# A change to a kernel

A Trainium2 kernel in raw Bass. Each change is traced through the code before it is run; then its result is given, and at the end why.

## The inputs

From the reference program:

~~~python
kernel_name = 'mk_seq_preln_d2_jaxref_r8_1a0a92'
~~~

The reference program's inputs, by name, type and shape:

~~~text
L0_attn_hidden_states: float32 [8, 512, 128]
L0_attn_w_q: float32 [32, 128]
L0_attn_w_k: float32 [32, 128]
L0_attn_w_v: float32 [32, 128]
L0_attn_w_o: float32 [128, 32]
L0_attn_gate: float32 [1]
L0_attn_memory: float32 [32, 32]
L0_attn_memory_norm: float32 [32]
L0_ffn_router_w: float32 [160, 128]
L0_ffn_expert_bias: float32 [160]
L0_ffn_w_gate: float32 [160, 64, 128]
L0_ffn_w_down: float32 [160, 128, 64]
L0_ffn_w_gate_shared: float32 [64, 128]
L0_ffn_w_down_shared: float32 [128, 64]
L1_attn_Wq: float32 [128, 128]
L1_attn_bq: float32 [128]
L1_attn_Wk: float32 [128, 128]
L1_attn_bk: float32 [128]
L1_attn_Wv: float32 [128, 128]
L1_attn_bv: float32 [128]
L1_attn_Wo: float32 [128, 128]
L1_attn_bo: float32 [128]
L1_ffn_w_freq_real: float32 [128, 128]
L1_ffn_w_freq_imag: float32 [128, 128]
L1_ffn_bias: float32 [128]
~~~

## The kernel

This version passes the check below. Parts that the changes do not touch are left out, as marked.

~~~python
from contextlib import ExitStack
import numpy as np
import concourse.bass as bass
from concourse import mybir
F32 = mybir.dt.float32
F16 = mybir.dt.float16
ALU = mybir.AluOpType
ACT = mybir.ActivationFunctionType
AX = mybir.AxisListType
NB, SEQ, H = 8, 512, 128
P = 128
NT = SEQ // P
DM = 32
NE, INTER = 160, 64
NP = NE // 2
NJ = NP + 1
GE = 40
NG = NE // GE
PPG = GE // 2
NH, HD = 16, 8
# ... lines 21 to 24 left out
NU = NT * NH // 2
LN_EPS, EPS, GATE_EPS = 1e-5, 1e-6, 1e-9
ROUTED_SCALE = 2.5
SAT = 16.64
BIG = 1e30
WS = 16.0
# ... lines 31 to 37 stand in the diff
PACK_D = [("cos", P), ("sin", P), ("nsin", P), ("fr", P), ("fi", P)]
def columns(pack):
    at, out = 0, {}
    for name, width in pack:
        out[name] = (at, at + width)
        at += width
    return out, at
COL_A, WIDTH_A = columns(PACK_A)
# ... lines 46 to 68 stand in the diff
    return lo, hi, lo - (P * t - HALF)
def chunk(t, c):
    if t == 0 and c == 0:
# ... lines 72 to 78 left out
def build(nc, x, pack_a, pack_b, pack_c, pack_d, w_up, w_down, out):
    with ExitStack() as ctx:
        def sb(name, shape, dt=F32):
            return ctx.enter_context(nc.sbuf_tensor(name, shape, dt))
        def sem(name):
            return ctx.enter_context(nc.semaphore(name))
# ... lines 85 to 87 left out
        side = ctx.enter_context(nc.psum_tensor("side", [P, 3, SEQ], F32))
# ... lines 89 to 95 left out
        wup = sb("wup", [P, 2, NP, P], F16)
        wdn = sb("wdn", [P, 2, NP, P], F16)
# ... lines 98 to 103 left out
        ffn = sb("ffn", [P, P])
        x2Tn = sb("x2Tn", [P, SEQ])
        x2S = sb("x2S", [P, 2, 2, SEQ], F16)
# ... lines 107 to 114 left out
        xh01, xh23 = sb("xh01", [P, NT, P]), sb("xh23", [P, NT, P])
        xh = [xh01, xh01, xh23, xh23]
        xin = sb("xin", [P, NT, P])
# ... lines 118 to 124 stand in the diff
        qk = sb("qk", [P, 8, SEQ], F16)
        qt = sb("qt", [P, 2, SEQ], F16)
# ... lines 127 to 129 left out
        cbT = sb("cbT", [DM, SEQ])
        lg, key, rep, ex = (sb(n, [P, NT, NE]) for n in ("lg", "key", "rep", "ex"))
        sel = rep
        ex1 = prob = wt = cw = ex
# ... lines 134 to 139 left out
        x2, x2b, x3, x3b = (rows[:, k] for k in range(4))
        stage = rows[:, :, :, :].rearrange("p (s a) t e -> p s (a t e)", s=2)
# ... lines 142 to 152 left out
        cxT = sb("cxT", [P, SEQ])
        x4T = cxT
        osb = sb("osb", [P, NT, P])
        s_a, s_b, s_c, s_x, s_out = sem("s_a"), sem("s_b"), sem("s_c"), sem("s_x"), sem("s_out")
        s_d = sem("s_d")
        s_w = [sem(f"s_w{k}") for k in range(2)]
        s_wr, s_wl = sem("s_wr"), sem("s_wl")
        s_gate, s_memn, s_rT, s_wds = sem("s_gate"), sem("s_memn"), sem("s_rT"), sem("s_wds")
        s_f1, s_f2, s_ffnw, s_ones = sem("s_f1"), sem("s_f2"), sem("s_ffnw"), sem("s_ones")
        s_z, s_t, s_u, s_g, s_h, s_y = (sem(n) for n in ("s_z", "s_t", "s_u", "s_g", "s_h", "s_y"))
# ... lines 163 to 169 stand in the diff
        s_rstd = [sem(f"s_rstd{n}") for n in range(4)]
        s_xh = [sem(f"s_xh{n}") for n in range(4)]
        (f_T1, f_qk0, f_v0, f_num, f_Tcomb, f_oproj, f_T2, f_router, f_cT) = (
            sem(n) for n in ("f_T1", "f_qk0", "f_v0", "f_num", "f_Tcomb", "f_oproj", "f_T2", "f_router", "f_cT"))
        (f_Ty, f_T3, f_v, f_v4, f_Tctx, f_proj, f_T4, f_ffn) = (
            sem(n) for n in ("f_Ty", "f_T3", "f_v", "f_v4", "f_Tctx", "f_proj", "f_T4", "f_ffn"))
        (s_x1T, s_low, s_elu, s_sg, s_v0, s_comb, s_cbT, s_x1, s_x2T, s_lg, s_ex, s_prob, s_wt, s_sc,
         s_parts) = (sem(n) for n in (
             "s_x1T", "s_low", "s_elu", "s_sg", "s_v0", "s_comb", "s_cbT", "s_x1", "s_x2T", "s_lg", "s_ex",
             "s_prob", "s_wt", "s_sc", "s_parts"))
        (s_x2, s_x2b, s_x3T, s_v, s_v4, s_cxT, s_x3, s_x3b, s_x4T, s_o) = (sem(n) for n in (
            "s_x2", "s_x2b", "s_x3T", "s_v", "s_v4", "s_cxT", "s_x3", "s_x3b", "s_x4T", "s_o"))
        f_AT, s_ATd, s_ATc, s_cT = sem("f_AT"), sem("s_ATd"), sem("s_ATc"), sem("s_cT")
        f_sc, s_sm, s_pr, f_pT, s_pT = sem("f_sc"), sem("s_sm"), sem("s_pr"), sem("f_pT"), sem("s_pT")
        s_pr2, s_pl = sem("s_pr2"), sem("s_pl")
        s_vr, s_vl, s_vs = sem("s_vr"), sem("s_vl"), sem("s_vs")
        f_pv, s_cx = sem("f_pv"), sem("s_cx")
# ... lines 187 to 194 left out
        def _(sp):
            def load_x(b):
                sp.wait_ge(s_x1, b)
                sp.dma_start(xin[:, :, :], xv[b]).then_inc(s_x, 16)
            load_x(0)
            sp.dma_start(pa[:, :], pack_a).then_inc(s_a, 16)
            sp.dma_start(pc[:, :], pack_c).then_inc(s_c, 16)
            sp.dma_start(pd, pack_d).then_inc(s_d, 16)
# ... lines 203 to 214 stand in the diff
            def epilogue():
                sp.wait_ge(s_o, NB)
                sp.dma_start(ov[NB - 1], osb[:, :, :]).then_inc(s_out, 16)
                sp.wait_ge(s_out, 16 * NB)
            run_batches(sp, lambda: None, iteration, epilogue)
        @block.tensor
        def _(pe):
            def transposes(bank, src):
                for t in range(NT):
                    last = pe.transpose(side[:, bank, t * P:(t + 1) * P], src(t), a["ident"])
                return last
            def setup():
# ... lines 227 to 232 left out
                pe.matmul(side[:, 1, 0:P], rT[:, 0, :], d["cos"], start=True, stop=False)
                pe.matmul(side[:, 1, 0:P], rT[:, 1, :], d["nsin"], start=False, stop=True).then_inc(s_f2, 1)
# ... lines 235 to 256 stand in the diff
                    for kt in kts:
                        at = at_cols[kt] - at_cols[kts[0]]
                        n = SEQ - kt * P
                        last = pe.matmul(side[:, bank, at:at + n], sg[:, 1, kt * P:(kt + 1) * P], sg[:, 0, kt * P:],
                                         start=True, stop=True)
                    last.then_inc(f_AT, 1)
            def l0_num(b):
# ... lines 264 to 266 left out
                for qt in range(NT):
                    for kt in range(qt + 1):
                        at = at_cols[kt] + (qt - kt) * P
# ... lines 270 to 275 left out
            def l0_Tcomb(b):
                pe.wait_ge(s_comb, b + 1)
                for t in range(NT):
                    last = pe.transpose(side[0:DM, 1, t * P:(t + 1) * P], comb[:, t, :], a["ident"])
                last.then_inc(f_Tcomb, 1)
# ... lines 281 to 301 stand in the diff
                        at = (g % 2) * SEQ + t * P
                        last = pe.transpose(bank[0:2 * GE, at:at + P],
                                            parts[:, t, g, :, :].rearrange("p k e -> p (k e)"), identh)
                    if g % 2:
                        last.then_inc(f_cT, 1)
            def l1_Ty(b, gates):
                pe.wait_ge(s_ysb, b + 1)
                pe.wait_ge(s_cT, NG // 2 * gates)
                if isinstance(b, int) and b == NB - 1:
                    pe.wait_ge(s_o, b)
                transposes(0, lambda t: ysb[:, t * P:(t + 1) * P]).then_inc(f_Ty, 1)
            def l1_T3(b):
                pe.wait_ge(s_xh[2], b + 1)
                transposes(1, lambda t: xh[2][:, t, :]).then_inc(f_T3, 1)
# ... lines 316 to 333 left out
            def scores(b, w):
# ... lines 335 to 338 left out
                else:
                    pe.wait_ge(s_sm, NU * b + w)
# ... lines 341 to 345 left out
            def turn_probs(b, w):
                t = w // (NH // 2)
                pe.wait_ge(s_pr, NU * b + w + 1)
                if w == 0:
                    pe.wait_ge(s_v4, b + 1)
                else:
                    pe.wait_ge(s_pT, NU * b + w)
# ... lines 353 to 358 left out
            def context(b, w):
                t, hp = w // (NH // 2), w % (NH // 2)
                pe.wait_ge(s_pl, NU * b + w + 1)
                if w == 0:
                    pe.wait_ge(s_vl, b + 1)
                if hp == 0 and t > 0:
                    pe.wait_ge(s_cx, NT * b + t)
# ... lines 366 to 372 left out
                last.then_inc(f_pv, 1)
            def l1_Tctx(b):
# ... lines 375 to 395 stand in the diff
                return pe.matmul(acc, w(1), v(0), start=False, stop=stop)
            def up(i, par, j, before):
                if j == 0:
                    pe.wait_ge(s_x2S, i + 1)
                if before or j >= 2:
                    pe.wait_ge(s_u, NJ * i + j - 1)
                n, w = (P, lambda k: wup[:, k, j, :]) if j < NP else (INTER, lambda k: wgs[:, k, :])
                three_passes(zp[0:n, (par + j) % 2, :], w, lambda k: x2S[:, par, k, :], True, True).then_inc(s_z, 1)
            def gates(i, par, j, before):
                if j == 0:
                    pe.wait_ge(s_cT, NG // 2 * (i + 1))
                if before or j >= 2:
                    pe.wait_ge(s_h, NJ * i + j - (1 if j >= 2 else 2))
# ... lines 409 to 411 left out
            def down(i, j):
                if j == 0:
                    pe.wait_ge(s_ysb, i)
                pe.wait_ge(s_hl, NJ * i + j + 1)
                n, w = (P, lambda k: wdn[:, k, j, :]) if j < NP else (INTER, lambda k: wds[:, k, :])
                three_passes(yp[:, :], w, lambda k: hh[0:n, j % 3, k, :], j == 0, j == NP).then_inc(s_y, 1)
# ... lines 418 to 439 left out
            def late(b, s):
                if 0 <= s - UNITS - 5 < NU:
                    context(b, s - UNITS - 5)
                if 0 <= s - UNITS < NU:
                    scores(b, s - UNITS)
            def linear(b, s, before):
                if s == T1:
                    l0_T1(b, before)
# ... lines 448 to 454 stand in the diff
                    l0_Tcomb(b)
                if s == OPROJ:
                    l0_oproj(b)
                if s == T2:
# ... lines 459 to 468 stand in the diff
                    if s < NP:
# ... lines 470 to 477 stand in the diff
                        down(i - 1, NJ - 3 + s)
                    if before:
                        late(i - 1, s)
            def prologue():
                pe.wait_ge(s_a, 16)
                pe.wait_ge(s_c, 16)
                setup()
                pe.wait_ge(s_memn, 1)
# ... lines 486 to 492 stand in the diff
                for s in range(NJ):
                    banded(NB - 1, s, NB)
                    late(NB - 1, s)
            run_batches(pe, prologue, iteration, epilogue)
        @block.scalar
        def _(act):
            def setup():
                act.wait_ge(s_a, 16)
                act.activation(sg_gate[:, 0:1], a["gate"], ACT.Exp, scale=-1.0).then_inc(s_gate, 1)
                act.wait_ge(s_f1, 1)
                act.activation(rT[:, :, :], side[:, 1:3, 0:P], ACT.Copy).then_inc(s_rT, 1)
                act.wait_ge(s_f2, 1)
                act.activation(ffn[:, :], side[:, 1, 0:P], ACT.Copy, scale=1.0 / H).then_inc(s_ffnw, 1)
# ... lines 506 to 521 stand in the diff
                        act.activation(AT[:, at_cols[kt] + P:at_cols[kt + 1]],
                                       side[:, bank, P:SEQ - kt * P], ACT.Copy).then_inc(s_ATc, 1)
                if s == TCOMB:
# ... lines 525 to 540 stand in the diff
                                       side[0:2 * GE, k, :].bitcast(F16), ACT.Copy).then_inc(s_cT, 1)
            def banded(b, s):
                w = s - UNITS
# ... lines 544 to 553 left out
                if 0 <= w - 1 < NU:
                    exps(b, w - 1)
# ... lines 556 to 562 stand in the diff
                for k in range(2):
                    last = act.activation(pr[:, w % 3, k, off:off + hi - lo], sm[:, w % 3, k, off:off + hi - lo],
                                          ACT.Exp, scale=-1.0, bias=mn[:, w % 3, k:k + 1])
                last.then_inc(s_pr, 1)
            def probs(b, w):
                t = w // (NH // 2)
                act.wait_ge(f_pT, NU * b + w + 1)
                src = side[:, 1, :].rearrange("p (k q) -> p k q", k=4)
                if w >= 2:
                    act.wait_ge(s_pl, NU * b + w - 1)
                if 0 < t < NT - 1:
                    act.activation(pT[:, w % 2, :, :], src, ACT.Copy, scale=PS).then_inc(s_pT, 1)
# ... lines 575 to 579 left out
            def rounded(i, j):
                n = P if j < NP else INTER
                act.wait_ge(s_h, NJ * i + j + 1)
# ... lines 583 to 597 stand in the diff
                        act.wait_ge(s_hl, NJ * i + s - 2)
                    act.activation(tb[0:n, s % 3, :], zp[0:n, (par + s) % 2, :], ACT.Tanh,
                                   scale=0.5 / WS).then_inc(s_t, 1)
                    if s >= 1:
# ... lines 602 to 621 stand in the diff
                act.activation(ysb[:, :], yp[:, :], ACT.Copy, scale=1.0 / WS).then_inc(s_ysb, 1)
                for s in range(NJ):
                    banded(NB - 1, s)
            run_batches(act, prologue, iteration, epilogue)
        @block.vector
        def _(dve):
# ... lines 628 to 630 left out
            def setup():
                dve.memset(va0[:, :, DM:DM + 1], 1.0).then_inc(s_ones, 1)
# ... lines 633 to 644 left out
                dve.tensor_copy(memn[:, DM:DM + 1], a["norm"][0:DM]).then_inc(s_memn, 1)
            def rest(dst, src):
                return dve.scalar_tensor_tensor(dst(1), src, WS, dst(0), ALU.mult, ALU.subtract)
            def late_setup():
                dve.wait_ge(s_b, 16)
                dve.tensor_scalar(bvs[:, :], c["bv"], WS, None, ALU.mult)
                for k in range(2):
                    last = dve.tensor_scalar(bqk_rest[:, 4 * k:4 * k + 4], c["bqk"][:, 4 * k:4 * k + 4],
                                             c["rest"][:, k:k + 1], None, ALU.mult)
# ... lines 654 to 664 stand in the diff
                for t in range(NT):
                    last = dve.bn_aggr(mv[n][:, t, :], stats[n][:, t, :])
                last.then_inc(s_var[n], 1)
            def norm_apply(n, src, b):
                dve.wait_ge(s_rstd[n], b + 1)
                for t in range(NT):
                    last = dve.tensor_scalar(xh[n][:, t, :], src[:, t, :], mv[n][:, t, 0:1], rstd[n][:, t:t + 1],
                                             ALU.subtract, ALU.mult)
# ... lines 673 to 691 stand in the diff
                        at = 2 * P if kt == 3 else 0
                        dve.tensor_tensor(AT[:, at_cols[kt]:at_cols[kt] + P], side[:, bank, at:at + P], a["causal"],
                                          ALU.mult).then_inc(s_ATd, 1)
                if s == NUM:
# ... lines 696 to 700 left out
                    for dst, lo in ((cmA, 0), (cmB, NT)):
                        link(dve.tensor_tensor(dst[:, :, :], v[:, lo:lo + NT, 0:DM],
                                               rc[:, lo:lo + NT].unsqueeze(2).to_broadcast([P, NT, DM]), ALU.mult),
                             wait=(lo == NT))
# ... lines 705 to 735 stand in the diff
                    link(dve.tensor_scalar(tot[:, 1, :], tot[:, 0, :], GATE_EPS, None, ALU.add))
                    link(dve.reciprocal(tot[:, 2, :], tot[:, 1, :]))
# ... lines 738 to 744 stand in the diff
            def banded(b, par, s):
                w = s - UNITS
# ... lines 747 to 752 stand in the diff
                    norm_apply(2, x2, b)
                if QKV <= s < QKV + 4:
                    for m, bank in ((2 * (s - QKV), 0), (2 * (s - QKV) + 1, 2)):
                        dve.wait_ge(s_qt, 8 * b + m + 1)
                        dve.scalar_tensor_tensor(qk[:, m, :], side[:, bank, :], c["bqk"][:, m:m + 1], qt[:, m % 2, :],
                                                 ALU.add, ALU.subtract).then_inc(s_qk, 1)
# ... lines 759 to 768 left out
                if 0 <= w - 3 < NU:
                    if w >= 5:
# ... lines 771 to 778 stand in the diff
                    v = side[:, 2, 0:NH * VW].rearrange("p (h k e) -> p h e k", h=NH, k=2)
                    dve.tensor_reduce(vs[:, :, :], v, AX.X, ALU.add).then_inc(s_vs, 1)
                    dve.wait_ge(s_vs, NT * b + t + 1)
# ... lines 782 to 791 stand in the diff
                    norm_apply(3, x3, b)
# ... lines 793 to 799 stand in the diff
                return dve.scalar_tensor_tensor(vf[0:n, m, :], side[0:n, bank, at:at + P], WS, bvs[0:n, :],
                                                ALU.mult, ALU.add)
            def wait_scores(b, w):
                dve.wait_ge(f_sc, NU * b + w + 1)
                if w >= 3:
                    dve.wait_ge(f_pT, NU * b + w - 2)
            def masked(b, w):
                lo, hi, off = window(w // (NH // 2))
                n = hi - lo
                for k in range(2):
                    last = dve.tensor_tensor_reduce(sm[:, w % 3, k, off:off + n],
                                                    side[:, 0, k * WIN + off:k * WIN + off + n],
                                                    c["band"][:, off:off + n], -1.0 / HD ** 0.5, 3e38, ALU.add, ALU.min,
                                                    mn[:, w % 3, k:k + 1])
                last.then_inc(s_sm, 1)
            def gated(i, j):
                dve.wait_ge(s_u, NJ * i + j + 1)
                if j < NP:
                    dve.wait_ge(s_g, NP * i + j + 1)
                    dve.tensor_tensor(tb[:, j % 3, :], gp[:, j % 2, :], tb[:, j % 3, :], ALU.mult).then_inc(s_h, 1)
# ... lines 820 to 826 stand in the diff
                    if s >= 1:
                        gated(i, s - 1)
                    elif before:
# ... lines 830 to 837 stand in the diff
                                             ALU.add, ALU.mult).then_inc(s_u, 1)
                if before:
                    dve.wait_ge(s_out, 16 * i)
# ... lines 841 to 847 stand in the diff
                for s in range(NJ):
                    if 0 <= s - UNITS < NU:
                        wait_scores(NB - 1, s - UNITS)
# ... lines 851 to 853 left out
        def _(pool):
            def rest(i, j):
                n = P if j < NP else INTER
                pool.wait_ge(s_hr, NJ * i + j + 1)
                pool.tensor_tensor(hh[0:n, j % 3, 1, :], tb[0:n, j % 3, :], hh[0:n, j % 3, 0, :],
                                   ALU.subtract).then_inc(s_hl, 1)
            def inverse_root(n, b):
                pool.wait_ge(s_var[n], b + 1)
                pool.tensor_tensor(ve[n][:, :].unsqueeze(2), mv[n][:, :, 1:2], a["eps"].unsqueeze(2), ALU.add)
                pool.drain()
                pool.tensor_tensor(rstd[n][:, :], ve[n][:, :], a["mhalf"], ALU.pow).then_inc(s_rstd[n], 1)
# ... lines 865 to 882 stand in the diff
                    pool.tensor_tensor(va[:, :, :, 1, 0:HD], heads_of(vf), va[:, :, :, 0, 0:HD],
                                       ALU.subtract).then_inc(s_vl, 1)
                w = s - UNITS - 3
# ... lines 886 to 892 stand in the diff
                    elif before:
# ... lines 894 to 905 stand in the diff
                for s in range(NJ):
                    banded(NB - 1, s)
            run_batches(pool, prologue, iteration, epilogue)
# ... lines 909 to 920 left out
def shape_constants():
# ... lines 922 to 925 left out
    rest = np.stack([part == 2, part == 1], axis=1)
# ... lines 927 to 937 left out
def kernel(L0_attn_hidden_states, L0_attn_w_q, L0_attn_w_k, L0_attn_w_v, L0_attn_w_o, L0_attn_gate, L0_attn_memory,
# ... lines 939 to 943 left out
    const, spread = shape_constants()
    rows = lambda v, n=P: np.broadcast_to(np.asarray(v)[None, :], (n, np.asarray(v).shape[0]))
    T = lambda v: np.asarray(v).T
# ... lines 947 to 953 stand in the diff
    in_b = packed(PACK_B, {
        **const, "wqk": wqk, "bqk": bqk.reshape(8, P).T, "wv": T(L1_attn_Wv), "wo": T(L1_attn_Wo),
# ... lines 956 to 971 left out
~~~

## The check

Each version is built for the chip and then run in the instruction-level simulator with its race detector on. The run must end, and the outputs must be finite and agree with the reference within bounds. A version can fail by a data race, a semaphore race, a deadlock, NaN or inf, wrong values, a read of memory that it has not written, or a refusal by the build. The simulator fills memory that was never written with NaN and refuses most reads of bytes that still belong to an earlier tile. The race detector takes semaphore waits and drains, with what follows from them, as order. Queue order serves between TensorE's matmuls and transposes, except in the row-tile case below; on another engine it does not order a compute instruction's write after an earlier compute instruction's read, whatever the distance. It also counts as data races, when nothing orders them, two engines on one PSUM bank and 32-partition quadrant, reads included; two matmuls from different row tiles of one tiling mode into one bank and quadrant; and two Pool instructions in which different Q7 cores both read or both write the same 16 partitions, the cores being counted from each operand's start partition. A wait on an engine's compute instruction covers its earlier compute instructions. Most reads of SBUF or PSUM bytes last written under another tensor's name are refused, padding included.

## Change 1, to the kernel above

~~~diff
--- before.py
+++ after.py
@@ -31,7 +31,7 @@
 GS = 1024.0
 CH = 8
 NCH = NP // CH
-PACK_A = [("ident", P), ("wq0", DM), ("wk0", DM), ("wv0", DM), ("causal", P), ("router", NE), ("ebias", 2 * NE),
+PACK_A = [("ident", P), ("wqk0", 2 * DM), ("wv0", DM), ("causal", P), ("router", NE), ("ebias", 2 * NE),
           ("gate", 1), ("mhalf", NT), ("eps", NT), ("wo0", P), ("mem", DM), ("norm", 1), ("normrow", DM)]
 PACK_B = [("wqk", 8 * P), ("wv", P), ("wo", P), ("band", WIN), ("bv", P), ("bo", P), ("fbias", P), ("bqk", 8),
           ("rest", 2), ("wgs", INTER), ("wds", P)]
@@ -46,23 +46,31 @@
 COL_B, WIDTH_B = columns(PACK_B)
 COL_D, WIDTH_D = columns(PACK_D)
 Y_BACK = 4
-LN3_B, T3, QKV = Y_BACK + 2, Y_BACK + 3, Y_BACK + 4
+LN3_A, LN3_B, T3, QKV = Y_BACK + 1, Y_BACK + 3, Y_BACK + 5, Y_BACK + 7
 UNITS = QKV + 4
 POST = UNITS + NU + 6
-PROJ, LN4_B, T4, FFN = POST + 1, POST + 3, POST + 4, POST + 5
-LN1_A, LN1_B, T1, QKV0 = POST - 9, POST - 7, POST, POST + 7
-CAUSAL, NUM, TCOMB, OPROJ = QKV0 + 3, QKV0 + 5, QKV0 + 6, QKV0 + 7
-LN2_B, T2, ROUTER = OPROJ + 2, OPROJ + 3, OPROJ + 4
-GATES = ROUTER + 6
-CT = GATES + 5
+PROJ, LN4_A, LN4_B, T4, FFN = POST + 2, POST + 3, POST + 5, POST + 12, POST + 14
+LN1_A, LN1_B, T1, QKV0 = POST - 9, POST - 7, POST, POST + 3
+CAUSAL, NUM, TCOMB, OPROJ = QKV0 + 5, QKV0 + 8, QKV0 + 10, QKV0 + 12
+LN2_A, LN2_B, T2, ROUTER = OPROJ + 1, OPROJ + 3, OPROJ + 5, OPROJ + 7
+X2S, KEEP, TOP = 2, Y_BACK + 2, UNITS + 1
+PICK, SEL, PROB, WEIGH, GATES = TOP + 2, TOP + 4, TOP + 6, TOP + 14, TOP + 16
+PARTS = GATES + 2
+CT = ROUTER + 2
+LINEAR_1, ROUTING_1 = LN1_A - 2, ROUTER - LN1_A + 2 + 1
+EARLY_SPLITS = [T1, QKV0, QKV0 + 2, QKV0 + 3, CAUSAL, CAUSAL + 1, NUM, TCOMB, OPROJ, LN2_B, T2, ROUTER]
+EARLY = len(EARLY_SPLITS)
+SPLITS = [4 + 5 * n for n in range(2 * NCH - EARLY)]
 assert CT < NJ - 1 and NJ % 3 == 0
 def run_batches(eng, prologue, iteration, epilogue):
     prologue()
-    iteration(0, 0, False, True)
-    with eng.Fori(0, NB // 2 - 1) as turn:
-        iteration(2 * turn + 1, 1, True, True)
-        iteration(2 * turn + 2, 0, True, True)
-    iteration(NB - 1, 1, True, False)
+    iteration(0, 0, False, True, True)
+    with eng.Fori(0, NB // 2 - 2) as turn:
+        iteration(2 * turn + 1, 1, True, True, True)
+        iteration(2 * turn + 2, 0, True, True, True)
+    iteration(NB - 3, 1, True, True, True)
+    iteration(NB - 2, 0, True, True, False)
+    iteration(NB - 1, 1, True, False, False)
     epilogue()
 def window(t):
     lo, hi = max(0, P * t - HALF), min(SEQ, P * t + P + HALF)
@@ -118,7 +126,7 @@
         x1 = sb("x1", [P, 2, NT, P])
         xT = sb("xT", [P, SEQ])
         x1T = x3T = xT
-        low, sg = sb("low", [DM, 2, SEQ]), sb("sg", [DM, 2, SEQ])
+        low, sg = sb("low", [2 * DM, SEQ]), sb("sg", [DM, 2, SEQ])
         elu = low
         va0 = sb("va0", [P, NT, DM + 1])
         at_cols = [0, SEQ, SEQ + 3 * P, SEQ + 5 * P, SEQ + 6 * P]
@@ -163,7 +171,7 @@
         s_hr, s_hl = sem("s_hr"), sem("s_hl")
         s_x2r, s_x2S = sem("s_x2r"), sem("s_x2S")
         f_qk, s_qt, s_qk = sem("f_qk"), sem("s_qt"), sem("s_qk")
-        s_wgr = sem("s_wgr")
+        s_wgr, s_xa = sem("s_wgr"), sem("s_xa")
         s_cw, s_p0 = sem("s_cw"), sem("s_p0")
         s_ysb = sem("s_ysb")
         s_var = [sem(f"s_var{n}") for n in range(4)]
@@ -203,12 +211,14 @@
             sp.dma_start(pb[:, :], pack_b).then_inc(s_b, 16)
             for n in range(2 * NCH):
                 k, src = n // 2, (w_up, w_down)[n % 2]
+                if n == EARLY + 2:
+                    load_x(1)
                 if n >= 2:
                     sp.wait_ge(s_wl, n - 1)
                 sp.dma_start(stage[:, n % 2, :], src[:, k * CH * P:(k + 1) * CH * P]).then_inc(s_w[n % 2], 16)
-            def iteration(i, par, before, after):
-                if after:
-                    load_x(i + 1)
+            def iteration(i, par, before, after, ahead):
+                if ahead:
+                    load_x(i + 2)
                 if before:
                     sp.wait_ge(s_o, i)
                     sp.dma_start(ov[i - 1], osb[:, :, :]).then_inc(s_out, 16)
@@ -235,22 +245,24 @@
                 pe.wait_ge(s_ffnw, 1)
             def l0_T1(b, before):
                 pe.wait_ge(s_xh[0], b + 1)
-                pe.wait_ge(s_cT, NG // 2 * b)
                 if before:
-                    pe.wait_ge(s_cx, NT * (b - 1))
+                    pe.wait_ge(s_cx, NT * (b - 2))
                 transposes(2, lambda t: xh[0][:, t, :]).then_inc(f_T1, 1)
             def l0_qkv(b, before):
                 pe.wait_ge(s_x1T, b + 1)
                 if before:
-                    pe.wait_ge(s_x4T, b - 1)
-                    pe.wait_ge(s_o, b - 1)
-                pe.matmul(side[0:DM, 0, :], a["wq0"], x1T[:, :], start=True, stop=True)
-                pe.matmul(side[0:DM, 1, :], a["wk0"], x1T[:, :], start=True, stop=True).then_inc(f_qk0, 1)
+                    pe.wait_ge(s_cxT, b - 2)
+                elif b > 0:
+                    pe.wait_ge(s_lg, b)
+                    pe.wait_ge(s_cT, NG // 2)
+                pe.matmul(side[0:2 * DM, 0, :], a["wqk0"], x1T[:, :], start=True, stop=True).then_inc(f_qk0, 1)
                 for t in range(NT):
                     last = pe.matmul(side[:, 2, t * DM:(t + 1) * DM], x1T[:, t * P:(t + 1) * P], a["wv0"],
                                      start=True, stop=True)
                 last.then_inc(f_v0, 1)
-            def l0_causal(b):
+            def l0_causal(b, before):
+                if before:
+                    pe.wait_ge(s_x3, b - 2)
                 pe.wait_ge(s_sg, b + 1)
                 pe.wait_ge(s_v0, b + 1)
                 for bank, kts in enumerate(((0,), (1,), (2, 3))):
@@ -281,21 +293,21 @@
             def l0_oproj(b):
                 pe.wait_ge(s_cbT, b + 1)
                 for t in range(NT):
-                    last = pe.matmul(side[:, 2, t * P:(t + 1) * P], cbT[:, t * P:(t + 1) * P], a["wo0"][0:DM],
+                    last = pe.matmul(side[:, 0, t * P:(t + 1) * P], cbT[:, t * P:(t + 1) * P], a["wo0"][0:DM],
                                      start=True, stop=True)
                 last.then_inc(f_oproj, 1)
             def l0_T2(b):
                 pe.wait_ge(s_xh[1], b + 1)
-                transposes(0, lambda t: xh[1][:, t, :]).then_inc(f_T2, 1)
+                transposes(1, lambda t: xh[1][:, t, :]).then_inc(f_T2, 1)
             def l0_router(b):
                 pe.wait_ge(s_x2T, b + 1)
                 for t in range(NT):
-                    last = pe.matmul(side[:, 1 + t // 2, (t % 2) * NE:(t % 2 + 1) * NE], x2Tn[:, t * P:(t + 1) * P],
+                    last = pe.matmul(side[:, t // 2, (t % 2) * NE:(t % 2 + 1) * NE], x2Tn[:, t * P:(t + 1) * P],
                                      a["router"], start=True, stop=True)
                 last.then_inc(f_router, 1)
-            def l0_cT(b):
+            def l0_cT(b, logits):
                 pe.wait_ge(s_parts, b + 1)
-                pe.wait_ge(s_lg, b + 1)
+                pe.wait_ge(s_lg, logits)
                 for g in range(NG):
                     bank = side[:, g // 2, :].bitcast(F16)
                     for t in range(NT):
@@ -375,21 +387,20 @@
                 pe.wait_ge(s_cx, NT * b + NT)
                 pe.wait_ge(s_sm, NU * b + NU)
                 transposes(0, lambda t: cx[:, t, :]).then_inc(f_Tctx, 1)
-            def project(f_sem, srcT, w):
+            def project(f_sem, bank, srcT, w):
                 for t in range(NT):
-                    last = pe.matmul(side[:, 1, t * P:(t + 1) * P], srcT[:, t * P:(t + 1) * P], w, start=True, stop=True)
+                    last = pe.matmul(side[:, bank, t * P:(t + 1) * P], srcT[:, t * P:(t + 1) * P], w, start=True, stop=True)
                 last.then_inc(f_sem, 1)
             def l1_proj(b):
                 pe.wait_ge(s_cxT, b + 1)
                 pe.wait_ge(s_pT, NU * b + NU)
-                project(f_proj, cxT, c["wo"])
+                project(f_proj, 1, cxT, c["wo"])
             def l1_T4(b):
                 pe.wait_ge(s_xh[3], b + 1)
-                transposes(0, lambda t: xh[3][:, t, :]).then_inc(f_T4, 1)
+                transposes(2, lambda t: xh[3][:, t, :]).then_inc(f_T4, 1)
             def l1_ffn(b):
                 pe.wait_ge(s_x4T, b + 1)
-                pe.wait_ge(s_x3, b + 1)
-                project(f_ffn, x4T, ffn[:, :])
+                project(f_ffn, 2, x4T, ffn[:, :])
             def three_passes(acc, w, v, start, stop):
                 pe.matmul(acc, w(0), v(0), start=start, stop=False)
                 pe.matmul(acc, w(0), v(1), start=False, stop=False)
@@ -448,7 +459,7 @@
                 if s == QKV0:
                     l0_qkv(b, before)
                 if s == CAUSAL:
-                    l0_causal(b)
+                    l0_causal(b, before)
                 if s == NUM:
                     l0_num(b)
                 if s == TCOMB:
@@ -459,10 +470,10 @@
                     l0_T2(b)
                 if s == ROUTER:
                     l0_router(b)
-                if s == CT:
-                    l0_cT(b)
-            def iteration(i, par, before, after):
-                for s in range(NJ):
+            def iteration(i, par, before, after, ahead):
+                for s in range(NJ):
+                    if not before and s == NP:
+                        pe.wait_ge(s_wds, 1)
                     if not before and s % CH == 0 and s < NP:
                         pe.wait_ge(s_wl, 2 * (s // CH) + 2)
                     up(i, par, s, before)
@@ -470,8 +481,12 @@
                         gates(i, par, s, before)
                     if before:
                         banded(i - 1, s, i + 1)
-                    if after:
-                        linear(i + 1, s, before)
+                    if not before:
+                        linear(1, s + LINEAR_1, False)
+                    if ahead:
+                        linear(i + 2, s, before)
+                    if after and s == CT:
+                        l0_cT(i + 1, i + 3 if ahead else i + 2)
                     if s >= 3:
                         down(i, s - 3)
                     elif before:
@@ -486,7 +501,7 @@
                 pe.wait_ge(s_ones, 2)
                 for s in range(NJ):
                     linear(0, s, False)
-                pe.wait_ge(s_wds, 1)
+                l0_cT(0, 1)
             def epilogue():
                 for j in range(NJ - 3, NJ):
                     down(NB - 1, j)
@@ -506,16 +521,16 @@
             def out_of_psum(dst, bank, full, value, done):
                 act.wait_ge(full, value)
                 act.activation(dst, side[:, bank, :], ACT.Copy).then_inc(done, 1)
-            def linear(b, par, s):
+            def linear(b, s):
                 if s == T1:
                     out_of_psum(x1T[:, :], 2, f_T1, b + 1, s_x1T)
                 if s == QKV0:
                     act.wait_ge(f_v0, b + 1)
                     act.activation(va0[:, :, 0:DM], side[:, 2, 0:NT * DM].rearrange("p (t e) -> p t e", t=NT),
                                    ACT.Copy).then_inc(s_v0, 1)
-                if s == QKV0 + 1:
+                if s == QKV0 + 2:
                     act.wait_ge(s_low, b + 1)
-                    act.activation(elu[:, :, :], low[:, :, :], ACT.Exp).then_inc(s_elu, 1)
+                    act.activation(elu[:, :], low[:, :], ACT.Exp).then_inc(s_elu, 1)
                 if s == CAUSAL + 1:
                     for bank, kt in enumerate((0, 1, 2)):
                         act.wait_ge(s_ATd, 4 * b + (1, 2, 4)[bank])
@@ -525,16 +540,18 @@
                     act.wait_ge(f_Tcomb, b + 1)
                     act.activation(cbT[:, :], side[0:DM, 1, :], ACT.Copy).then_inc(s_cbT, 1)
                 if s == T2:
-                    out_of_psum(x2Tn[:, :], 0, f_T2, b + 1, s_x2T)
-                    act.wait_ge(s_x2T, b + 1)
-                    act.activation(x2S[:, par, 0, :], x2Tn[:, :], ACT.Copy).then_inc(s_x2r, 1)
+                    out_of_psum(x2Tn[:, :], 1, f_T2, b + 1, s_x2T)
                 if s == ROUTER + 1:
                     act.wait_ge(s_lg, b + 1)
                     act.activation(ex[:, :, :], lg[:, :, :], ACT.Exp, scale=-1.0).then_inc(s_ex, 1)
+            def routing(b, par, s, at):
+                if s == X2S:
+                    act.wait_ge(s_x2T, b + 1)
+                    act.activation(x2S[:, par, 0, :], x2Tn[:, :], ACT.Copy).then_inc(s_x2r, 1)
                 if s == GATES + 1:
                     act.wait_ge(s_cw, b + 1)
                     act.activation(parts[:, :, :, 0, :], grouped(cw), ACT.Copy).then_inc(s_p0, 1)
-                if s == CT:
+                if at == CT:
                     for k in range(NG // 2):
                         act.wait_ge(f_cT, NG // 2 * b + k + 1)
                         act.activation(cT[0:2 * GE, par, 2 * k:2 * k + 2, :].rearrange("p g t -> p (g t)"),
@@ -556,7 +573,7 @@
                 if s == POST:
                     out_of_psum(cxT[:, :], 0, f_Tctx, b + 1, s_cxT)
                 if s == T4:
-                    out_of_psum(x4T[:, :], 0, f_T4, b + 1, s_x4T)
+                    out_of_psum(x4T[:, :], 2, f_T4, b + 1, s_x4T)
             def exps(b, w):
                 lo, hi, off = window(w // (NH // 2))
                 act.wait_ge(s_sm, NU * b + w + 1)
@@ -583,15 +600,20 @@
                 if j >= 3 or not (isinstance(i, int) and i == 0):
                     act.wait_ge(s_y, NJ * i + j - 2)
                 act.activation(hh[0:n, j % 3, 0, :], tb[0:n, j % 3, :], ACT.Copy).then_inc(s_hr, 1)
-            def iteration(i, par, before, after):
+            def iteration(i, par, before, after, ahead):
                 for s in range(NJ):
                     if s == 3 and before:
                         act.wait_ge(s_y, NJ * i)
                         act.activation(ysb[:, :], yp[:, :], ACT.Copy, scale=1.0 / WS).then_inc(s_ysb, 1)
                     if before and s > 0:
                         banded(i - 1, s - 1)
+                    if not before and s > 0:
+                        linear(1, s - 1 + LINEAR_1)
+                        split_beside(s - 1)
                     if after and s > 0:
-                        linear(i + 1, 1 - par, s - 1)
+                        routing(i + 1, 1 - par, s - 1 - (0 if before else ROUTING_1), s - 1)
+                    if ahead and s > 0:
+                        linear(i + 2, s - 1)
                     n = P if s < NP else INTER
                     act.wait_ge(s_z, NJ * i + s + 1)
                     if before or s >= 3:
@@ -602,20 +624,25 @@
                         rounded(i, s - 1)
                     elif before:
                         rounded(i - 1, NJ - 1)
-            def round_weights():
-                for n in range(2 * NCH):
-                    k, dst = n // 2, (wup, wdn)[n % 2]
-                    act.wait_ge(s_w[n % 2], 16 * (n // 2 + 1))
-                    act.activation(dst[:, 0, k * CH:(k + 1) * CH, :], stage[:, n % 2, :].rearrange(
-                        "p (j e) -> p j e", j=CH), ACT.Copy, scale=WS).then_inc(s_wr, 1)
+            def split(n):
+                k, dst = n // 2, (wup, wdn)[n % 2]
+                act.wait_ge(s_w[n % 2], 16 * (n // 2 + 1))
+                act.activation(dst[:, 0, k * CH:(k + 1) * CH, :], stage[:, n % 2, :].rearrange(
+                    "p (j e) -> p j e", j=CH), ACT.Copy, scale=WS).then_inc(s_wr, 1)
+            def split_beside(s):
+                if s in SPLITS:
+                    split(EARLY + SPLITS.index(s))
             def prologue():
                 setup()
+                for s in range(NJ):
+                    linear(0, s)
+                    if s in EARLY_SPLITS:
+                        split(EARLY_SPLITS.index(s))
+                for s in range(NJ):
+                    routing(0, 0, s, s)
                 act.wait_ge(s_b, 16)
                 act.activation(wgs[:, 0, :], c["wgs"], ACT.Copy, scale=WS)
                 act.activation(wds[:, 0, :], c["wds"][0:INTER], ACT.Copy, scale=WS).then_inc(s_wgr, 1)
-                for s in range(NJ):
-                    linear(0, 0, s)
-                round_weights()
             def epilogue():
                 rounded(NB - 1, NJ - 1)
                 act.wait_ge(s_y, NJ * NB)
@@ -654,11 +681,14 @@
                 dve.wait_ge(s_wgr, 1)
                 rest(lambda k: wgs[:, k, :], c["wgs"])
                 rest(lambda k: wds[:, k, :], c["wds"][0:INTER]).then_inc(s_wds, 1)
-                for n in range(2 * NCH):
-                    k, dst = n // 2, (wup, wdn)[n % 2]
-                    dve.wait_ge(s_wr, n + 1)
-                    rest(lambda q: dst[:, q, k * CH:(k + 1) * CH, :],
-                         stage[:, n % 2, :].rearrange("p (j e) -> p j e", j=CH)).then_inc(s_wl, 1)
+            def split(n):
+                k, dst = n // 2, (wup, wdn)[n % 2]
+                dve.wait_ge(s_wr, n + 1)
+                rest(lambda q: dst[:, q, k * CH:(k + 1) * CH, :],
+                     stage[:, n % 2, :].rearrange("p (j e) -> p j e", j=CH)).then_inc(s_wl, 1)
+            def split_beside(s):
+                if s in SPLITS:
+                    split(EARLY + SPLITS.index(s))
             def norm_stats(n, src, b):
                 for t in range(NT):
                     link(dve.bn_stats(stats[n][:, t, :], src[:, t, :]), wait=(t == NT - 1))
@@ -673,19 +703,22 @@
                 last.then_inc(s_xh[n], 1)
             def tiles(ap):
                 return ap.rearrange("p (t e) -> p t e", t=NT)
-            def linear(b, par, s):
+            def linear(b, s):
                 if s == LN1_A:
                     dve.wait_ge(s_x, 16 * b + 16)
                     norm_stats(0, xin, b)
                 if s == LN1_B:
                     norm_apply(0, xin, b)
-                if s == QKV0:
+                if s == QKV0 + 1:
                     dve.wait_ge(f_qk0, b + 1)
-                    dve.tensor_scalar(low[:, :, :], side[0:DM, 0:2, :], 0.0, None, ALU.min).then_inc(s_low, 1)
-                if s == QKV0 + 2:
+                    dve.tensor_scalar(low[:, :], side[0:2 * DM, 0, :], 0.0, None, ALU.min).then_inc(s_low, 1)
+                if s == QKV0 + 3:
                     dve.wait_ge(s_elu, b + 1)
-                    dve.scalar_tensor_tensor(sg[:, :, :], side[0:DM, 0:2, :], 0.0, elu[:, :, :], ALU.max,
-                                             ALU.add).then_inc(s_sg, 1)
+                    for n in range(2):
+                        strip = slice(n * DM, (n + 1) * DM)
+                        last = dve.scalar_tensor_tensor(sg[:, n, :], side[strip, 0, :], 0.0, elu[strip, :], ALU.max,
+                                                        ALU.add)
+                    last.then_inc(s_sg, 1)
                 if s == CAUSAL:
                     for bank, kt in ((0, 0), (1, 1), (2, 2), (2, 3)):
                         dve.wait_ge(f_AT, 3 * b + bank + 1)
@@ -705,31 +738,37 @@
                     dve.tensor_tensor(comb[:, :, :], cmA[:, :, :], cmB[:, :, :], ALU.add).then_inc(s_comb, 1)
                 if s == OPROJ:
                     dve.wait_ge(f_oproj, b + 1)
-                    dve.tensor_tensor(x1[:, par], tiles(side[:, 2, :]), xin[:, :, :], ALU.add).then_inc(s_x1, 1)
-                    dve.wait_ge(s_x1, b + 1)
-                    norm_stats(1, x1[:, par], b)
+                    dve.tensor_tensor(xin[:, :, :], tiles(side[:, 0, :]), xin[:, :, :], ALU.add).then_inc(s_xa, 1)
+                if s == LN2_A:
+                    dve.wait_ge(s_xa, b + 1)
+                    norm_stats(1, xin, b)
                 if s == LN2_B:
-                    norm_apply(1, x1[:, par], b)
-                if s == T2 + 1:
-                    dve.wait_ge(s_x2r, b + 1)
-                    dve.tensor_tensor(x2S[:, par, 1, :], x2Tn[:, :], x2S[:, par, 0, :], ALU.subtract).then_inc(s_x2S, 1)
+                    norm_apply(1, xin, b)
                 if s == ROUTER:
                     dve.wait_ge(f_router, b + 1)
-                    dve.tensor_tensor(lg[:, :, :].rearrange("p (u v) e -> p u (v e)", u=2), side[:, 1:3, 0:2 * NE],
+                    dve.tensor_tensor(lg[:, :, :].rearrange("p (u v) e -> p u (v e)", u=2), side[:, 0:2, 0:2 * NE],
                                       a["ebias"].unsqueeze(1).to_broadcast([P, 2, 2 * NE]), ALU.add).then_inc(s_lg, 1)
                     dve.wait_ge(s_lg, b + 1)
                     link(dve.tensor_scalar(key[:, :, :], lg[:, :, :], SAT, -87.0, ALU.min, ALU.max))
-                if s == ROUTER + 1:
+            def routing(b, par, s):
+                if s == KEEP:
+                    dve.tensor_copy(x1[:, par], xin[:, :, :]).then_inc(s_x1, 1)
+                if s == X2S + 1:
+                    dve.wait_ge(s_x2r, b + 1)
+                    dve.tensor_tensor(x2S[:, par, 1, :], x2Tn[:, :], x2S[:, par, 0, :], ALU.subtract).then_inc(s_x2S, 1)
+                if s == TOP:
                     for t in range(NT):
                         link(dve.max(top[:, t, :], key[:, t, :]), wait=(t == NT - 1))
-                if s == ROUTER + 2:
+                if s == PICK:
                     for t in range(NT):
                         link(dve.match_replace(rep[:, t, :], top[:, t, :], key[:, t, :], -BIG), wait=(t == NT - 1))
-                if s == ROUTER + 3:
+                if s == SEL:
                     dve.wait_ge(s_ex, b + 1)
                     dve.tensor_scalar(ex1[:, :, :], ex[:, :, :], 1.0, None, ALU.add)
                     link(dve.tensor_tensor(sel[:, :, :], rep[:, :, :], key[:, :, :], ALU.not_equal))
-                    dve.reciprocal(prob[:, :, :], ex1[:, :, :]).then_inc(s_prob, 1)
+                for t in range(NT):
+                    if s == PROB + 2 * t:
+                        dve.reciprocal(prob[:, t, :], ex1[:, t, :]).then_inc(s_prob, 1)
                 if s == GATES:
                     dve.wait_ge(s_wt, b + 1)
                     link(dve.tensor_reduce(tot[:, 0, :], wt[:, :, :], AX.X, ALU.add))
@@ -738,7 +777,7 @@
                     link(dve.tensor_scalar(tot[:, 3, :], tot[:, 2, :], GS * ROUTED_SCALE / 2 / WS, None, ALU.mult))
                     dve.tensor_tensor(cw[:, :, :], wt[:, :, :], tot[:, 3, :].unsqueeze(2).to_broadcast([P, NT, NE]),
                                       ALU.mult).then_inc(s_cw, 1)
-                if s == GATES + 2:
+                if s == PARTS:
                     dve.wait_ge(s_p0, b + 1)
                     dve.tensor_tensor(parts[:, :, :, 1, :], grouped(cw), parts[:, :, :, 0, :],
                                       ALU.subtract).then_inc(s_parts, 1)
@@ -747,6 +786,7 @@
                 if s == Y_BACK:
                     dve.wait_ge(f_Ty, b + 1)
                     dve.tensor_tensor(x2[:, :, :], tiles(side[:, 0, :]), x1[:, par], ALU.add).then_inc(s_x2, 1)
+                if s == LN3_A:
                     dve.wait_ge(s_x2, b + 1)
                     norm_stats(2, x2, b)
                 if s == LN3_B:
@@ -771,8 +811,6 @@
                         dve.wait_ge(f_pv, NU * b + w - 4)
                     dve.wait_ge(s_pT, NU * b + w - 2)
                     dve.tensor_copy(pS[:, (w - 3) % 2, 0], pT[:, (w - 3) % 2]).then_inc(s_pr2, 1)
-                if 0 <= w < NU:
-                    masked(b, w)
                 if w >= 5 and (w - 5) % (NH // 2) == NH // 2 - 1 and w - 5 < NU:
                     t = (w - 5) // (NH // 2)
                     dve.wait_ge(f_pv, NU * b + (t + 1) * NH // 2)
@@ -782,10 +820,13 @@
                     link(dve.reciprocal(rd[:, :].unsqueeze(2), vs[:, :, HD:HD + 1]))
                     dve.tensor_tensor(cx[:, t, :].rearrange("p (h e) -> p h e", h=NH), vs[:, :, 0:HD],
                                       rd[:, :].unsqueeze(2).to_broadcast([P, NH, HD]), ALU.mult).then_inc(s_cx, 1)
+                if 0 <= w < NU:
+                    masked(b, w)
                 if s == PROJ:
                     dve.wait_ge(f_proj, b + 1)
                     dve.wait_ge(s_x2b, b + 1)
                     dve.tensor_tensor(x3[:, :, :], tiles(side[:, 1, :]), x2b[:, :, :], ALU.add).then_inc(s_x3, 1)
+                if s == LN4_A:
                     dve.wait_ge(s_x3, b + 1)
                     norm_stats(3, x3, b)
                 if s == LN4_B:
@@ -793,7 +834,7 @@
                 if s == FFN:
                     dve.wait_ge(f_ffn, b + 1)
                     dve.wait_ge(s_x3b, b + 1)
-                    dve.tensor_tensor(osb[:, :, :], tiles(side[:, 1, :]), x3b[:, :, :], ALU.add).then_inc(s_o, 1)
+                    dve.tensor_tensor(osb[:, :, :], tiles(side[:, 2, :]), x3b[:, :, :], ALU.add).then_inc(s_o, 1)
             def values(m, bank, at):
                 lo, hi = chunk_tokens(m)
                 n = hi - lo
@@ -820,7 +861,7 @@
                 else:
                     dve.tensor_scalar(tb[0:INTER, j % 3, :], tb[0:INTER, j % 3, :], 0.5 / WS, None,
                                       ALU.mult).then_inc(s_h, 1)
-            def iteration(i, par, before, after):
+            def iteration(i, par, before, after, ahead):
                 for s in range(NJ):
                     if before and 0 <= s - 1 - UNITS < NU:
                         wait_scores(i - 1, s - 1 - UNITS)
@@ -830,8 +871,13 @@
                         gated(i - 1, NJ - 1)
                     if before and s > 0:
                         banded(i - 1, 1 - par, s - 1)
+                    if not before and s > 0:
+                        linear(1, s - 1 + LINEAR_1)
+                        split_beside(s - 1)
                     if after and s > 0:
-                        linear(i + 1, 1 - par, s - 1)
+                        routing(i + 1, 1 - par, s - 1 - (0 if before else ROUTING_1))
+                    if ahead and s > 0:
+                        linear(i + 2, s - 1)
                     n = P if s < NP else INTER
                     dve.wait_ge(s_t, NJ * i + s + 1)
                     dve.scalar_tensor_tensor(tb[0:n, s % 3, :], tb[0:n, s % 3, :], 1.0, zp[0:n, (par + s) % 2, :],
@@ -841,7 +887,11 @@
             def prologue():
                 setup()
                 for s in range(NJ):
-                    linear(0, 0, s)
+                    linear(0, s)
+                    if s in EARLY_SPLITS:
+                        split(EARLY_SPLITS.index(s))
+                for s in range(NJ):
+                    routing(0, 0, s)
                 late_setup()
             def epilogue():
                 gated(NB - 1, NJ - 1)
@@ -865,18 +915,21 @@
             def linear(b, s):
                 if s == LN1_A:
                     inverse_root(0, b)
-                if s == OPROJ:
+                if s == LN2_A + 1:
                     inverse_root(1, b)
-                if s == GATES - 2:
-                    pool.wait_ge(s_prob, b + 1)
+            def routing(b, s):
+                if s == WEIGH:
+                    pool.wait_ge(s_prob, NT * (b + 1))
                     pool.tensor_tensor(wt[:, :, :], prob[:, :, :], sel[:, :, :], ALU.mult).then_inc(s_wt, 1)
             def banded(b, s):
                 bias = lambda n: c[n].unsqueeze(1).to_broadcast([P, NT, P])
-                if s == Y_BACK:
+                if s == LN3_A + 1:
                     inverse_root(2, b)
+                if s == QKV:
                     pool.tensor_tensor(x2b[:, :, :], x2[:, :, :], bias("bo"), ALU.add).then_inc(s_x2b, 1)
-                if s == PROJ:
+                if s == LN4_A + 1:
                     inverse_root(3, b)
+                if s == LN4_B + 2:
                     pool.tensor_tensor(x3b[:, :, :], x3[:, :, :], bias("fbias"), ALU.add).then_inc(s_x3b, 1)
                 if s == UNITS + 1:
                     pool.wait_ge(s_vr, b + 1)
@@ -886,7 +939,7 @@
                 if 0 <= w < NU:
                     pool.wait_ge(s_pr2, NU * b + w + 1)
                     pool.tensor_tensor(pS[:, w % 2, 1], pT[:, w % 2], pS[:, w % 2, 0], ALU.subtract).then_inc(s_pl, 1)
-            def iteration(i, par, before, after):
+            def iteration(i, par, before, after, ahead):
                 for s in range(NJ):
                     if s >= 1:
                         rest(i, s - 1)
@@ -894,12 +947,18 @@
                         rest(i - 1, NJ - 1)
                     if before and s > 0:
                         banded(i - 1, s - 1)
+                    if not before and s > 0:
+                        linear(1, s - 1 + LINEAR_1)
                     if after and s > 0:
-                        linear(i + 1, s - 1)
+                        routing(i + 1, s - 1 - (0 if before else ROUTING_1))
+                    if ahead and s > 0:
+                        linear(i + 2, s - 1)
             def prologue():
                 pool.wait_ge(s_a, 16)
                 for s in range(NJ):
                     linear(0, s)
+                for s in range(NJ):
+                    routing(0, s)
                 pool.wait_ge(s_b, 16)
             def epilogue():
                 rest(NB - 1, NJ - 1)
@@ -947,7 +1006,7 @@
     col = lambda v: np.asarray(v)[:, None]
     bias2 = np.concatenate([np.asarray(L0_ffn_expert_bias)] * 2)
     in_a = packed(PACK_A, {
-        **const, "wq0": T(L0_attn_w_q), "wk0": T(L0_attn_w_k), "wv0": T(L0_attn_w_v), "router": T(L0_ffn_router_w),
+        **const, "wqk0": np.concatenate([T(L0_attn_w_q), T(L0_attn_w_k)], axis=1), "wv0": T(L0_attn_w_v), "router": T(L0_ffn_router_w),
         "ebias": rows(bias2), "gate": rows(L0_attn_gate), "wo0": T(L0_attn_w_o), "mem": np.asarray(L0_attn_memory),
         "norm": col(L0_attn_memory_norm), "normrow": rows(L0_attn_memory_norm)})
     wqk, bqk = stacked(T(L1_attn_Wq), T(L1_attn_Wk)), stacked(rows(L1_attn_bq, 1), rows(L1_attn_bk, 1))
~~~

### Trace

1. The hunks in order.
 - Packs: `wq0`/`wk0` become `wqk0`, same width.
 - Schedule constants; `run_batches` gains `ahead`.
 - `low` becomes [64,512].
 - New semaphore `s_xa`.
 - SP: `load_x(1)` moves inside the weight loop, and iterations call `load_x(i+2)`.
 - PE: new waits in T1, qkv and causal. oproj goes from bank 2 to 0, T2 from 0 to 1, router to banks 0-1, T4 from 0 to 2, ffn from 1 to 2. `l0_cT` takes `logits`, and the `s_wds` wait moves.
 - ACT and DVE: `linear` splits into `linear` and `routing`, weight splits are spread out, x1 is formed in `xin` and copied by KEEP, and `masked` moves later.
 - Pool: slots move.
 - Host packing of `wqk0`.

2. Constants, with NJ=81 and NU=32.
 - LN3_A 5, LN3_B 7, T3 9, QKV 11, UNITS 15, POST 53, PROJ 55, LN4_A 56, LN4_B 58, T4 65, FFN 67.
 - LN1_A 44, LN1_B 46, T1 53, QKV0 56, CAUSAL 61, NUM 64, TCOMB 66, OPROJ 68, LN2_A 69, LN2_B 71, T2 73, ROUTER 75, CT 77.
 - KEEP 6, TOP 16, SEL 20, PROB 22/24/26/28, WEIGH 30, GATES 32, PARTS 34.
 - LINEAR_1=42, ROUTING_1=34. `EARLY_SPLITS` has 12 distinct slots; `SPLITS` is 4,9,...,39, which is 8. Together 20 = 2*NCH.

3. Batch coverage. Iteration 0 runs linear(1), linear(2) and routing(1). Fori has 2 turns, i=1..4, which run linear 3..6. i=5 runs linear(7), i=6 runs routing(7), i=7 runs neither. Parities 1,0,1,0,1,0,1 follow. Every batch has one linear, one routing and one cT. Closed.

4. Does SP deadlock at n=14? It waits on `s_x1` 1, incremented by KEEP in DVE's prologue routing(0), after early splits 0..11. Those need DMAs 0..11 only, issued before. DMA 14 then needs `s_wl` 13, which is split(12) at iteration-0 slot 4, fed by DMA 12, already issued. linear(1) LN1_A falls at slot 2 with x(1) loaded. `load_x(2)` waits for `s_x1` 2, KEEP(1) at slot 34+6=40, and linear(2) reads it at 44. PE at s=48 wants `s_wl` 14 (slot 9), and at s=72 wants 20 (slot 39). No cycle.

5. Is `xin` overwritten early? It is loaded after `s_x1 >= b`, which is on the KEEP copy, the last DVE reader; that increment covers earlier DVE reads. `s_x` therefore has one load in flight. The in-place add at OPROJ follows `f_oproj`, which descends through PE from `s_xh[0]`, so norm_apply's reads are done. Its result is waited on through `s_xa` at LN2_A.

6. Does KEEP destroy an x1 still needed? In iteration i, banded(i-1, 1-par) reads `x1[:, 1-par]` at slot 4, and routing(i+1, 1-par) writes the same half at slot 6. Queue order does not order that write after the read, but the reader increments `s_x2` and slot 5 executes `dve.wait_ge(s_x2, b + 1)`. Closed by LN3_A.

7. The q/k merge. One matmul writes bank 0 partitions 0-63; DVE clips 64 partitions, and ACT exponentiates in place. Then `side[strip, 0, :]` and `elu[strip, :]` both start at 0 or at 32, with output at 0. There is one PSUM and one SBUF tensor input, so the two-PSUM-input limit and the Trainium skill's hang rule on two SBUF inputs in different quadrants (VectorE page) do not bite. Values match q then k as before. `low` is a fresh 2 KiB row, fully written before Exp. `s_low` and `s_elu` order the chain, and CAUSAL's `s_sg` is on the second instruction.

8. Banks in a middle iteration i, b=i+2. T1 writes bank 2 after `s_cx >= 4i`, all of banded(i-1)'s contexts; DVE's earlier ffn reads precede that. qkv writes bank 0 after `s_cxT >= i`, so the Tctx read is over, and bank 2 after `s_x1T`. Causal writes bank 1 after `s_x3 >= i`, the PROJ read; banks 0 and 2 follow `s_sg` and `s_v0`.

9. T4 at 65 now writes bank 2 with only the `s_xh[3]` wait, from slot 58. Are causal's bank 2 readers finished? num at 64 multiplies the AT blocks those readers produce, so its waits on them precede T4 in TensorE order. num's own wait lines and its output bank are in omitted lines; nothing printed puts num in bank 2. FFN at 67 additionally follows Tcomb's `s_comb` wait.

10. Later banks. Tcomb takes bank 1; oproj bank 0 after `s_cbT`, itself after `s_comb`; T2 bank 1 after `s_xh[1]`, with the cbT read done. Router takes banks 0-1 after `s_x2T`, with DVE's oproj read before `s_xh[1]`. cT waits for `s_lg` i+3, exactly the lg of batch i+2. With ahead False at i=6, `s_lg` 8 is old, yet T4's `s_xh[3]` wait already covers the PROJ read of bank 1 and proj's `s_cxT` covers bank 0. Next iteration, Ty waits for `s_cT` 2(i+1), and T3's `s_xh[2]` covers the ffn read of bank 2 before QKV.

11. Iteration 0 has before False. qkv(1) waits for `s_lg` 1 and `s_cT` 2; qkv(2) waits for `s_lg` 2, the router(1) read. T1(1) and T1(2) follow `s_xh[0]`, which DVE sets after its previous batch's reads. Closed.

12. Shared routing buffers. x2Tn is rewritten at 73 after X2S (slot 2, or 36 in iteration 0). ex is rewritten by ACT after `s_lg`, which DVE sets after PARTS, itself after `s_p0`. rep is rewritten after `s_wt`. The router's rewrite of lg comes after `s_ex` at SEL. prob's four increments match `NT * (b + 1)`. ex1's completion is carried by the link before the reciprocals.

13. Stage shares bytes with x2..x3b. All splits end at slot 39 of iteration 0; x2 is written in iteration 1 after `f_Ty`, by a PE that waited for `s_wl` 20. It is the same tensor, so naming holds.

14. Cross-engine slots. LN2_A 69, Pool root at 70, LN2_B at 71: Pool's preceding `rest(i, 70)` needs gated(70), which DVE ran before. Pool at 6 against LN3_B 7 and at 57 against LN4_B 58 are alike. The delayed `masked(w)` waits for `f_pv` of unit w-5; PE issues context(w-5) before scores(w), needing Pool one slot earlier. No cycle. x2b and x3b follow `s_var[2]` and `s_var[3]`.

15. The `s_wds` wait at s==80 of iteration 0 precedes the first `wgs` use and carries `s_b` for later PE weights. ACT and DVE order `s_wgr` then `s_wds` after routing(0). SBUF shrinks by 2 KiB.

16. Forecast: no fault follows from printed lines. The riskiest new access is KEEP's write to x1, closed by `dve.wait_ge(s_x2, b + 1)`. The residual doubt is T4 in bank 2 beside the unprinted num. A pass is expected.

Verdict before the run: it passes the check (chance of passing: 80 in 100).

### Result

The version passed the check.

## Why change 1 passed

A near version deadlocked:

~~~text
DeadlockException: Deadlock detected!
simulate(): machine quiescent with 45 timeline(s) still parked — deadlock:
  core 0 I-15101: parked on SemWait { wait: SyncWait { sync_type: semaphore, id: 103, ant_name: Some("s_x"), wait_mode: sem_ge_imm, wait_value: Some(32), wait_reg: None }, receive_overhead_ns: 7 }
  core 0 I-20748: parked on SemWait { wait: SyncWait { sync_type: semaphore, id: 136, ant_name: Some("s_var0"), wait_mode: sem_ge_imm, wait_value: Some(2), wait_reg: None }, receive_overhead_ns: 35 }
[cut]
~~~

From that version to this one:

~~~diff
--- before.py
+++ after.py
@@ -212,10 +212,10 @@
             for n in range(2 * NCH):
                 k, src = n // 2, (w_up, w_down)[n % 2]
+                if n == EARLY + 2:
+                    load_x(1)
                 if n >= 2:
                     sp.wait_ge(s_wl, n - 1)
                 sp.dma_start(stage[:, n % 2, :], src[:, k * CH * P:(k + 1) * CH * P]).then_inc(s_w[n % 2], 16)
             def iteration(i, par, before, after, ahead):
-                if not before:
-                    load_x(1)
                 if ahead:
                     load_x(i + 2)
~~~

The easiest break is the load of batch 1's input in SP's weight loop. `if n == EARLY + 2: load_x(1)` fires at n=14, before `sp.wait_ge(s_wl, n - 1)` asks for 13. `load_x(1)` itself needs only `s_x1` 1, which KEEP gives in DVE's prologue `routing(0, 0, s)`. EARLY is 12, so `s_wl` 13 comes from `split(12)`, which DVE reaches at slot 4 of iteration 0. Before it, at slot 2, `linear(1, s - 1 + LINEAR_1)` hits LN1_A (2+42=44) and waits for `s_x` 32.

The near version issued `load_x(1)` only in SP's iteration 0, after the whole weight loop. SP then waited at n=14 for `s_wl` 13, DVE waited for `s_x` 32 before the split that gives it, and the load that gives `s_x` 32 lay behind SP's wait. The message prints exactly `s_x` at 32. It also prints `s_var0` at 2, which is Pool's `inverse_root(0, 1)` waiting on DVE's statistics. SP's own parked wait is in the cut part, so that side is likely, read from the code. The deciding rule, that each engine's stream stops at an unmet wait, comes from the code's order and fits the message.

On a chip. No chip run of this version is shown, and a pass in the simulator leaves that open.

The trace in hindsight. Step 4 decided it: it counted DMA 14 against `s_wl` 13, `split(12)` at slot 4 and LN1_A at slot 2, with x(1) already loaded, which is the cycle that the near version closes. No step fails, but step 10's `s_cT` 2(i+1) for Ty holds only if i is renumbered to the next iteration; counted from iteration i, `banded(i - 1, s, i + 1)` makes it 2(i+2) there. Step 16 named KEEP's write as the riskiest access, while the near version shows the placement of `load_x(1)` to be at least as delicate. Step 9 rested on omitted lines of `l0_num` for bank 2; the pass settles T4 beside it for the checker only.

To carry over. When a prefetch loop is spread across compute slots, find the first loop trip whose wait is satisfied only inside the main loop, and check that every load which the consumer waits for before that slot is issued ahead of that trip's wait.
